# A change to a kernel

A Trainium2 kernel in Tile for eight cores. Each change is traced through the code before it is run; then its result is given, and at the end why.

## The reference

~~~python
import numpy as np
import jax
import jax.numpy as jnp
def _softmax(x, axis=-1):
    return jax.nn.softmax(x, axis=axis)
def _gelu(x):
    return jax.nn.gelu(x, approximate=True)
def _silu(x):
    return jax.nn.silu(x)
def _sigmoid(x):
    return jax.nn.sigmoid(x)
def _layernorm(x, axis=-1, eps=1e-05):
    m = jnp.mean(x, axis=axis, keepdims=True)
    v = jnp.var(x, axis=axis, keepdims=True)
    return (x - m) / jnp.sqrt(v + eps)
def _scatter_add(tgt, idx, src, axis=0):
    return tgt.at[idx].add(src)
def _segment_sum(src, seg, n):
    return jax.ops.segment_sum(src, seg, n)
kernel_name = 'mk_cond_resid_d1_seqx_r2_73e926'
def setup_float32(seed: int=0):
    np.random.seed(seed)
    _w = jnp.asarray
    def _rec_inputs():
        import jax
        import jax.numpy as jnp
        _rk = jax.random.key(0)
        x = 0.0001044 + 1 * jax.random.normal(jax.random.fold_in(_rk, 1), (16, 512, 512), jnp.float32)
        _lenS = 512 - jax.random.randint(jax.random.fold_in(_rk, 7), (16,), 0, max(1, 512 // 4) + 1, jnp.int32)
        _lenS2 = 512 - jax.random.randint(jax.random.fold_in(_rk, 8), (16,), 0, max(1, 512 // 4) + 1, jnp.int32)
        cond_1024 = 0.00141218 + 0.997886 * jax.random.normal(jax.random.fold_in(_rk, 11), (16, 512), jnp.float32)
        return (x, cond_1024)
    x, cond_1024 = _rec_inputs()
    def _L0_cond_setup():
        import jax, jax.numpy as jnp
        import numpy as np
        B, T, C = (64, 256, 512)
        key = jax.random.key(0)
        ks = jax.random.split(key, 17)
        s_in = 1.0 / np.sqrt(C)
        def lin(kw, kb, fan_in):
            s = 1.0 / np.sqrt(fan_in)
            W = jax.random.uniform(kw, (C, fan_in), jnp.float32, -s, s)
            b = jax.random.uniform(kb, (C,), jnp.float32, -s, s)
            return (W, b)
        Wxz, bxz = lin(ks[0], ks[1], C)
        Whz, bhz = lin(ks[2], ks[3], C)
        Wxr, bxr = lin(ks[4], ks[5], C)
        Whr, bhr = lin(ks[6], ks[7], C)
        Wxh, bxh = lin(ks[8], ks[9], C)
        Whh, bhh = lin(ks[10], ks[11], C)
        Whq, bhq = lin(ks[12], ks[13], C)
        X = jax.random.normal(ks[14], (B, T, C), jnp.float32)
        h0 = jax.random.normal(ks[15], (B, C), jnp.float32)
        return {'X': X, 'h0': h0, 'Wxz': Wxz, 'bxz': bxz, 'Whz': Whz, 'bhz': bhz, 'Wxr': Wxr, 'bxr': bxr, 'Whr': Whr, 'bhr': bhr, 'Wxh': Wxh, 'bxh': bxh, 'Whh': Whh, 'bhh': bhh, 'Whq': Whq, 'bhq': bhq}
    _L0_cond_all = _L0_cond_setup()
    _L0_cond_in = {k: v for k, v in _L0_cond_all.items() if k in ('Wxz', 'bxz', 'Whz', 'bhz', 'Wxr', 'bxr', 'Whr', 'bhr', 'Wxh', 'bxh', 'Whh', 'bhh', 'Whq', 'bhq')}
    del _L0_cond_all
    return {'x': x, 'cond_1024': cond_1024, 'L0_cond_Wxz': _L0_cond_in['Wxz'], 'L0_cond_bxz': _L0_cond_in['bxz'], 'L0_cond_Whz': _L0_cond_in['Whz'], 'L0_cond_bhz': _L0_cond_in['bhz'], 'L0_cond_Wxr': _L0_cond_in['Wxr'], 'L0_cond_bxr': _L0_cond_in['bxr'], 'L0_cond_Whr': _L0_cond_in['Whr'], 'L0_cond_bhr': _L0_cond_in['bhr'], 'L0_cond_Wxh': _L0_cond_in['Wxh'], 'L0_cond_bxh': _L0_cond_in['bxh'], 'L0_cond_Whh': _L0_cond_in['Whh'], 'L0_cond_bhh': _L0_cond_in['bhh'], 'L0_cond_Whq': _L0_cond_in['Whq'], 'L0_cond_bhq': _L0_cond_in['bhq']}
def reference_float32(x, cond_1024, L0_cond_Wxz, L0_cond_bxz, L0_cond_Whz, L0_cond_bhz, L0_cond_Wxr, L0_cond_bxr, L0_cond_Whr, L0_cond_bhr, L0_cond_Wxh, L0_cond_bxh, L0_cond_Whh, L0_cond_bhh, L0_cond_Whq, L0_cond_bhq):
    import jax
    import jax.numpy as jnp
    def _L0_cond_ref(X, h0, Wxz, bxz, Whz, bhz, Wxr, bxr, Whr, bhr, Wxh, bxh, Whh, bhh, Whq, bhq):
        import jax, jax.numpy as jnp
        import numpy as np
        B, T, C = (64, 256, 512)
        Xz = jnp.einsum('btc,hc->tbh', X, Wxz) + bxz
        Xr = jnp.einsum('btc,hc->tbh', X, Wxr) + bxr
        Xh = jnp.einsum('btc,hc->tbh', X, Wxh) + bxh
        def step(H, xs):
            xz, xr, xh = xs
            Z = jax.nn.sigmoid(xz + H @ Whz.T + bhz)
            R = jax.nn.sigmoid(xr + H @ Whr.T + bhr)
            H_tilda = jnp.tanh(xh + R * H @ Whh.T + bhh)
            H_new = Z * H + (1.0 - Z) * H_tilda
            Y = H_new @ Whq.T + bhq
            return (H_new, Y)
        _, Ys = jax.lax.scan(step, h0, (Xz, Xr, Xh))
        return jnp.transpose(Ys, (1, 0, 2))
    x = x + _L0_cond_ref(x, cond_1024, L0_cond_Wxz, L0_cond_bxz, L0_cond_Whz, L0_cond_bhz, L0_cond_Wxr, L0_cond_bxr, L0_cond_Whr, L0_cond_bhr, L0_cond_Wxh, L0_cond_bxh, L0_cond_Whh, L0_cond_bhh, L0_cond_Whq, L0_cond_bhq)
    return x
_drawn_inputs = setup_float32
def setup_float32(seed=0):
    import zlib
    import numpy as np
    out = dict(_drawn_inputs(seed))
    spreads = {}
    factors = {'cond_1024': 3.353,
     'L0_cond_bxz': 22.801,
     'L0_cond_Whz': 4.098,
     'L0_cond_bhz': 24.378,
     'L0_cond_Wxr': 8.0,
     'L0_cond_bxr': 200.0,
     'L0_cond_Whr': 8.0,
     'L0_cond_bhr': 200.0,
     'L0_cond_bxh': 4.701,
     'L0_cond_bhh': 4.614}
    for name, (base, spread) in spreads.items():
        noise = np.random.default_rng([zlib.crc32(name.encode()), seed]).standard_normal(out[name].shape)
        drawn = base * np.exp(spread * noise) if base else spread * noise
        out[name] = jnp.asarray(drawn.astype(out[name].dtype))
    for name, factor in factors.items():
        out[name] = (out[name] * factor).astype(out[name].dtype)
    return out
def setup_inputs():
    return {k: jnp.asarray(v).astype(jnp.bfloat16) for k, v in setup_float32(0).items()}
def reference(**inputs):
    out = reference_float32(**{k: v.astype(jnp.float32) for k, v in inputs.items()})
    return jax.tree.map(lambda v: v.astype(jnp.bfloat16), out)
~~~

## The kernel

This version passes the check below.

~~~python
from concourse import bass, mybir
import concourse.tile as tile
BF = mybir.dt.bfloat16
F32 = mybir.dt.float32
AF = mybir.ActivationFunctionType
ALU = mybir.AluOpType
T, C = 512, 512
S = 10
L = 48
W = 32
M = W + L
NB = 2
NC = S * NB
G = 6
NT = L // G
ROWS = G * NC
GS = [6, 6, 6, 6, 6, 6, 6, 4, 2]
G0 = [sum(GS[:i]) for i in range(len(GS))]
NG = len(GS)
P = "L0_cond_"
GATES = ("r", "z", "h")
def input_shard_spec():
    ax = ("core_a", "core_b", "hbm")
    return {"x": (ax, None, None), "cond_1024": (ax, None)}
def kernel(tc, ins, outs):
    nc = tc.nc
    x, cond, out = ins["x"], ins["cond_1024"], outs[0]
    XB = T * C
    def rows_of(t, b, t0, n):
        return bass.AP(t, b * XB + t0 * C, [[L * C, S], [C, n], [1, C]])
    with (
        tc.sbuf_pool(name="const", bufs=1) as cp,
        tc.sbuf_pool(name="work", bufs=3) as wk,
        tc.psum_pool(name="ps", bufs=1) as ps,
    ):
        warm = cp.tile([128, C], BF, name="warm")
        nc.vector.memset(warm[:], 0.0)
        ident = cp.tile([128, 128], BF, name="ident")
        nc.gpsimd.memset(ident[:], 1.0)
        nc.gpsimd.affine_select(
            out=ident[:], in_=ident[:], compare_op=ALU.is_equal, fill=0.0, base=0,
            pattern=[[-1, 128]], channel_multiplier=1,
        )
        xn = [cp.tile([128, C], BF, name=f"xn{i}") for i in range(NT)]
        xe = cp.tile([64, C], BF, name="xe")
        small = cp.tile([32, 128], BF, name="small")
        wnat = {}
        def load_x(eng, i):
            for b in range(NB):
                eng.dma_start(out=xn[i][60 * b:60 * b + 60, :], in_=rows_of(x, b, G * i, G))
        def load_w(n):
            t = cp.tile([128, 4, C], BF, name="wn_" + n)
            nc.sync.dma_start(out=t[:], in_=ins[P + n].rearrange("(a p) c -> p a c", p=128))
            wnat[n] = t
        load_x(nc.scalar, 0)
        load_x(nc.scalar, 1)
        for i, n in enumerate(("bxr", "bxz", "bxh", "bhr", "bhz", "bhh")):
            nc.gpsimd.dma_start(out=small[4 * i:4 * i + 4, :], in_=ins[P + n].rearrange("(a p) -> a p", p=128))
        nc.gpsimd.dma_start(out=small[24:32, :], in_=cond.rearrange("b (a p) -> b a p", p=128))
        for n in ("Wxr", "Wxz", "Wxh", "Whr", "Whz", "Whh"):
            load_w(n)
        for i in range(2, NT):
            load_x(nc.sync, i)
        for b in range(NB):
            nc.sync.dma_start(out=xe[W * b:W * b + W, :], in_=x[b, L * S:T, :])
        load_w("Whq")
        wps = ps.tile([128, C], F32, tag="q1", name="wps")
        for i in range(7):
            nc.tensor.matmul(wps[:], warm[:, 0:128], warm[:], start=True, stop=True)
        junk = cp.tile([128, 8], BF, name="junk")
        nc.scalar.activation(junk[:], warm[:, 0:8], AF.Sigmoid)
        comb = cp.tile([32, 20], BF, name="comb")
        nc.gpsimd.memset(comb[:], 0.0)
        for lo, hi, base in ((0, 20, -12), (0, 12, 0)):
            nc.gpsimd.affine_select(
                out=comb[:, lo:hi], in_=comb[:, lo:hi], compare_op=ALU.not_equal, fill=1.0, base=base,
                pattern=[[-1, hi - lo]], channel_multiplier=1,
            )
        sel = cp.tile([128, 128], BF, name="sel")
        nc.gpsimd.affine_select(
            out=sel[:], in_=ident[:], compare_op=ALU.not_equal, fill=1.0, base=-ROWS,
            pattern=[[0, 128]], channel_multiplier=1,
        )
        xy = cp.tile([128, NG + 1, C], BF, name="xy")
        for g in range(NG + 1):
            if g == NG or GS[g] < G:
                nc.gpsimd.memset(xy[:, g, :], 0.0)
        for b in range(NB):
            nc.sync.dma_start(out=xy[W * b:W * b + W, NG, :], in_=x[b, 0:W, :])
        nc.sync.dma_start(
            out=xy[ROWS:ROWS + 1, :, :],
            in_=bass.AP(ins[P + "bhq"], 0, [[0, 1], [0, NG + 1], [1, C]]),
        )
        for g, n in enumerate(GS):
            for b in range(NB):
                nc.sync.dma_start(out=xy[S * n * b:S * n * b + S * n, g, :], in_=rows_of(x, b, W + G0[g], n))
        TAGS = ["pr0", "pr1", "pz0", "pz1", "ph0", "ph1", "q0", "q1"]
        Q = ["q0", "q1"]
        rot = [0, 0]
        def ps_any(shape, dt, q=False):
            tags = Q if q else TAGS
            tag = tags[rot[q] % len(tags)]
            rot[q] += 1
            return ps.tile(shape, dt, tag=tag, name="pst")
        def evac(o, i, eng):
            if eng == "act":
                nc.scalar.activation(o, i, AF.Copy)
            else:
                nc.vector.tensor_copy(o, i)
        wT = {n: cp.tile([128, 4, C], BF, name="wT_" + n) for n in ("Wxr", "Wxz", "Wxh", "Whr", "Whz", "Whh", "Whq")}
        def trans_w(n):
            for q in range(4):
                p2 = ps_any([128, C], BF)
                for a in range(4):
                    nc.tensor.transpose(p2[:, 128 * a:128 * a + 128], wnat[n][:, a, 128 * q:128 * q + 128], ident[:])
                evac(wT[n][:, q, :], p2[:], "act" if q % 2 else "dve")
        def trans_w_part(n, k):
            p2 = ps_any([128, C], BF, q=True)
            for a in range(4):
                nc.tensor.transpose(p2[:, 128 * a:128 * a + 128], wnat[n][:, a, 128 * k:128 * k + 128], ident[:])
            return lambda eng="act": evac(wT[n][:, k, :], p2[:], eng)
        xT = [cp.tile([128, 4, ROWS if i < NT else 64], BF, name=f"xT{i}") for i in range(NT + 1)]
        def trans_x(i, q=True):
            src, rows = (xn[i], ROWS) if i < NT else (xe, 64)
            p2 = ps_any([128, 4, 128], BF, q=q)
            for k in range(4):
                nc.tensor.transpose(p2[:, k, 0:rows], src[0:rows, 128 * k:128 * k + 128], ident[0:rows, 0:rows])
            return lambda eng="act": evac(xT[i][:], p2[:, :, 0:rows], eng)
        xp = {g: cp.tile([128, L, 4, NC + NB], BF, name="xp_" + g) for g in GATES}
        bias = cp.tile([128, 3, 4], F32, name="bias")
        def proj(g, m, i, q=True):
            gi = GATES.index(g)
            n = "Wx" + g
            if i < NT:
                pp = ps_any([128, G, S, NB], F32, q=q)
                mv = lambda k: xT[i][:, k, :].rearrange("p (b k j) -> p j k b", k=S, j=G)
                o = xp[g][:, G * i:G * i + G, m, 0:NC]
                src = pp[:].rearrange("p j k b -> p j (k b)")
            else:
                pp = ps_any([128, W, NB], F32, q=q)
                mv = lambda k: xT[i][:, k, :].rearrange("p (b j) -> p j b", b=NB)
                o = xp[g][:, 0:W, m, NC:NC + NB]
                src = pp[:]
            for k in range(4):
                nc.tensor.matmul(pp[:], wT[n][:, k, 128 * m:128 * m + 128], mv(k), start=(k == 0), stop=(k == 3))
            def fin(eng="act"):
                if eng == "act":
                    nc.scalar.activation(o, src, AF.Identity, bias=bias[:, gi, m:m + 1])
                else:
                    nc.vector.tensor_scalar(o, src, bias[:, gi, m:m + 1], None, op0=ALU.add)
            return fin
        rows_g = [NC * n for n in GS] + [NB * W]
        hist = [cp.tile([128, 4, 128], BF, name=f"hist{g}") for g in range(NG + 1)]
        for g in range(NG + 1):
            nc.gpsimd.memset(hist[g][:, :, rows_g[g]:128], 0.0)
        recv = [nc.dram_tensor(f"recv{g}", [8, rows_g[g], C], BF) for g in range(NG + 1)]
        recv = [r.ap() if hasattr(r, "ap") else r for r in recv]
        yt = [cp.tile([rows_g[g], C], BF, name=f"y{g}") for g in range(NG + 1)]
        def y_part(g, q4):
            sl = slice(128 * q4, 128 * q4 + 128)
            py = ps_any([128, 128], F32, q=True)
            nc.tensor.matmul(py[:], sel[0:ROWS + 1, :], xy[0:ROWS + 1, g, sl], start=True, stop=False)
            for k in range(4):
                nc.tensor.matmul(py[:], hist[g][:, k, :], wT["Whq"][:, k, sl], start=False, stop=(k == 3))
            def fin(eng="act"):
                evac(yt[g][:, sl], py[0:rows_g[g], :], eng)
                if q4 == 3:
                    send_y(g)
            return fin
        def send_y(g):
            rc = recv[g][:, :, :]
            sem = cc.sems[g]
            inc = cc.remote_dma_broadcast_einops(rc, yt[g][:], remote_sem=sem, repeat="R p f -> S R p f")
            cc.wait_inc(sem, inc, acquire=[rc])
            if g < NG:
                n = GS[g]
                dst = bass.AP(out, (W + G0[g]) * C, [[XB, 8 * NB], [L * C, S], [1, n * C]])
                src = bass.AP(rc.tensor, 0, [[S * n * C, 8 * NB], [n * C, S], [1, n * C]])
            else:
                dst = bass.AP(out, 0, [[XB, 8 * NB], [1, W * C]])
                src = bass.AP(rc.tensor, 0, [[W * C, 8 * NB], [1, W * C]])
            nc.sync.dma_start(out=dst, in_=src)
        fill = []
        for i in range(2, NT + 1):
            units = [(0, G * i, proj, (g, m, i)) for g in GATES for m in range(4)]
            tx = (0, G * i, trans_x, (i,))
            fill = (fill[:-1] + [tx] + fill[-1:] if fill else []) + units
        for k in range(4):
            fill.append((0, M, trans_w_part, ("Whq", k)))
        for g in [NG] + list(range(NG)):
            t = W if g == NG else W + G0[g] + GS[g]
            for q4 in range(4):
                fill.append((t + 1, 2 * M, y_part, (g, q4)))
        def take(j):
            if fill and fill[0][0] <= j:
                f = fill.pop(0)
                assert j + 1 < f[1], (j, f[1], f[3])
                return f[2](*f[3])
            return None
        st = {}
        def xin(j, g, h):
            c, off = (j, 0) if j < L else (j - L, NB)
            return xp[g][:, c, 2 * h:2 * h + 2, off:off + NC]
        def seed(j, g):
            tiles = [ps.tile([128, 2, NC], F32, tag=f"p{g}{h}", name="p" + g) for h in range(2)]
            for h in range(2):
                nc.tensor.matmul(tiles[h][:], ident[:], xin(j, g, h), start=True, stop=False)
            st[g] = tiles
        def mms(pt2, n, ms, kh, src, last=False):
            for m in ms:
                for k in range(2):
                    nc.tensor.matmul(
                        pt2[m // 2][:, m % 2, :],
                        wT[n][:, 2 * kh + k, 128 * m:128 * m + 128], src[:, k, :],
                        start=False, stop=(last and k == 1 and m % 2 == 1),
                    )
        def half(tag, name):
            return [wk.tile([128, 2, NC], BF, tag=f"{tag}{h}", name=name) for h in range(2)]
        LO, HI = (0, 1), (2, 3)
        def step(j, H, hooks=(None, None, None)):
            pr = st["r"]
            if hooks[0]:
                hooks[0]()
                seed(j, "r")
                pr = st["r"]
                mms(pr, "Whr", LO, 0, H[0])
                mms(pr, "Whr", LO, 1, H[1], last=True)
            elif st["full"]:
                mms(pr, "Whr", LO, 0, st["A"][0])
                mms(pr, "Whr", LO, 1, st["A"][1], last=True)
            else:
                mms(pr, "Whr", LO, 1, st["A"][1])
                mms(pr, "Whr", LO, 0, H[0], last=True)
            mms(pr, "Whr", HI, 0, H[0])
            mms(pr, "Whr", HI, 1, H[1], last=True)
            R, RH = half("R", "R"), half("RH", "RH")
            for h in range(2):
                nc.scalar.activation(R[h][:], pr[h][:], AF.Sigmoid)
            for h in range(2):
                nc.vector.tensor_tensor(RH[h][:], R[h][:], H[h][:], op=ALU.mult)
            if hooks[1]:
                hooks[1]()
                seed(j, "z")
            pz = st["z"]
            for ms in (LO, HI):
                mms(pz, "Whz", ms, 0, H[0])
                mms(pz, "Whz", ms, 1, H[1], last=True)
            Z, Zc, ZH = half("Z", "Z"), half("Zc", "Zc"), half("ZH", "ZH")
            for h in range(2):
                nc.scalar.activation(Z[h][:], pz[h][:], AF.Sigmoid)
                nc.scalar.activation(Zc[h][:], pz[h][:], AF.Sigmoid, scale=-1.0)
            for h in range(2):
                nc.vector.tensor_tensor(ZH[h][:], Z[h][:], H[h][:], op=ALU.mult)
            if hooks[2]:
                hooks[2]()
                seed(j, "h")
            ph = st["h"]
            mms(ph, "Whh", LO, 0, RH[0])
            mms(ph, "Whh", HI, 0, RH[0])
            mms(ph, "Whh", LO, 1, RH[1], last=True)
            mms(ph, "Whh", HI, 1, RH[1], last=True)
            more = j + 1 < M
            if more:
                seed(j + 1, "r")
            f1 = take(j)
            full = not (fill and fill[0][0] <= j)
            if more:
                seed(j + 1, "z")
                if full:
                    mms(st["r"], "Whr", LO, 0, ZH[0])
                mms(st["r"], "Whr", LO, 1, ZH[1])
            TT, A = half("T", "T"), half("A", "A")
            for h in range(2):
                nc.scalar.activation(TT[h][:], ph[h][:], AF.Tanh)
            Hn = half("H", "Hn")
            for h in range(2):
                nc.vector.tensor_tensor(A[h][:], TT[h][:], Zc[h][:], op=ALU.mult)
            for h in range(2):
                nc.vector.tensor_tensor(Hn[h][:], A[h][:], ZH[h][:], op=ALU.add)
            st["A"], st["full"] = A, full
            f2 = take(j)
            if more:
                seed(j + 1, "h")
            for f in (f1, f2):
                if f:
                    f()
            for h in range(2):
                if j < W:
                    nc.gpsimd.tensor_copy(
                        hist[NG][:, 2 * h:2 * h + 2, 0:NB * W].rearrange("p a (b j) -> p a b j", b=NB)[:, :, :, j],
                        Hn[h][:, :, 0:NB],
                    )
                else:
                    g = max(i for i in range(NG) if G0[i] <= j - W)
                    nc.gpsimd.tensor_copy(
                        hist[g][:, 2 * h:2 * h + 2, 0:rows_g[g]].rearrange("p a (b k j) -> p a b k j", b=NB, k=S)[:, :, :, :, j - W - G0[g]],
                        Hn[h][:].rearrange("p a (k b) -> p a b k", b=NB),
                    )
            return Hn
        with tc.collective(
            replica_groups=[list(range(8))], sems=NG + 1,
            shared_outs=[r[:, :, :] for r in recv],
        ) as cc:
            E = mybir.EngineType
            with tc.manual_schedule(engines={E.PE, E.Activation, E.DVE, E.Pool}):
                trans_x(0, q=False)("dve")
                pt = ps_any([128, 20], F32)
                nc.tensor.matmul(pt[:], small[:], comb[:], start=True, stop=True)
                nc.vector.tensor_copy(bias[:].rearrange("p g a -> p (g a)"), pt[:, 0:12])
                H = half("H", "H0")
                for h in range(2):
                    nc.vector.memset(H[h][:], 0.0)
                    nc.vector.tensor_copy(
                        H[h][:, :, 0:NB].rearrange("p a b -> p b a"),
                        pt[:, 12:20].rearrange("p (b a) -> p b a", b=NB)[:, :, 2 * h:2 * h + 2],
                    )
                trans_x(1, q=False)("act")
                for g in GATES:
                    trans_w("Wx" + g)
                    for m in range(4):
                        for i in (0, 1):
                            proj(g, m, i, q=False)("act" if i else "dve")
                trans_x(2, q=False)("act")
                st["r"] = None
                H = step(0, H, [lambda g=g: trans_w("Wh" + g) for g in ("r", "z", "h")])
                for j in range(1, M):
                    H = step(j, H)
                n = 0
                while fill:
                    n += 1
                    f = fill.pop(0)
                    f[2](*f[3])("act" if n % 2 else "dve")
~~~

## The check

Each version is built for the chip and then run in the instruction-level simulator with its race detector on. The run must end, and the outputs must be finite and agree with the reference within bounds. A version can fail by a data race, a semaphore race, a deadlock, NaN or inf, wrong values, a read of memory that it has not written, or a refusal by the build. The simulator fills memory that was never written with NaN and refuses most reads of bytes that still belong to an earlier tile. Tile gives a tile its slot at its first write; tiles of one tag take their slots in the order in which the code first writes them, while other ready work may be reordered; a deadlock over slots is found when the kernel is built.

## Change 1, to the kernel above

~~~diff
--- before.py
+++ after.py
@@ -31,6 +31,7 @@
     with (
         tc.sbuf_pool(name="const", bufs=1) as cp,
         tc.sbuf_pool(name="work", bufs=3) as wk,
+        tc.sbuf_pool(name="xt", bufs=3) as xtp,
         tc.psum_pool(name="ps", bufs=1) as ps,
     ):
         warm = cp.tile([128, C], BF, name="warm")
@@ -43,21 +44,28 @@
         )
         xn = [cp.tile([128, C], BF, name=f"xn{i}") for i in range(NT)]
         xe = cp.tile([64, C], BF, name="xe")
-        small = cp.tile([32, 128], BF, name="small")
+        small = {g: cp.tile([16 if g == "r" else 8, 128], BF, name="small_" + g) for g in GATES}
         wnat = {}
         def load_x(eng, i):
             for b in range(NB):
                 eng.dma_start(out=xn[i][60 * b:60 * b + 60, :], in_=rows_of(x, b, G * i, G))
         def load_w(n):
-            t = cp.tile([128, 4, C], BF, name="wn_" + n)
+            t = cp.tile([128, 4, C], BF, name="wn_" + n) if n != "Whq" else wnat["Wxr"]
             nc.sync.dma_start(out=t[:], in_=ins[P + n].rearrange("(a p) c -> p a c", p=128))
             wnat[n] = t
+        def load_small(eng, g, n, row):
+            src = cond.rearrange("b (a p) -> b a p", p=128) if n == "cond" else ins[P + n].rearrange("(a p) -> a p", p=128)
+            eng.dma_start(out=small[g][row:row + (8 if n == "cond" else 4), :], in_=src)
+        load_w("Wxr")
         load_x(nc.scalar, 0)
-        load_x(nc.scalar, 1)
-        for i, n in enumerate(("bxr", "bxz", "bxh", "bhr", "bhz", "bhh")):
-            nc.gpsimd.dma_start(out=small[4 * i:4 * i + 4, :], in_=ins[P + n].rearrange("(a p) -> a p", p=128))
-        nc.gpsimd.dma_start(out=small[24:32, :], in_=cond.rearrange("b (a p) -> b a p", p=128))
-        for n in ("Wxr", "Wxz", "Wxh", "Whr", "Whz", "Whh"):
+        load_x(nc.sync, 1)
+        load_small(nc.scalar, "r", "bxr", 0)
+        load_small(nc.scalar, "r", "bhr", 4)
+        load_small(nc.gpsimd, "r", "cond", 8)
+        for g in ("z", "h"):
+            load_small(nc.gpsimd, g, "bx" + g, 0)
+            load_small(nc.gpsimd, g, "bh" + g, 4)
+        for n in ("Wxz", "Wxh", "Whr", "Whz", "Whh"):
             load_w(n)
         for i in range(2, NT):
             load_x(nc.sync, i)
@@ -69,18 +77,30 @@
             nc.tensor.matmul(wps[:], warm[:, 0:128], warm[:], start=True, stop=True)
         junk = cp.tile([128, 8], BF, name="junk")
         nc.scalar.activation(junk[:], warm[:, 0:8], AF.Sigmoid)
-        comb = cp.tile([32, 20], BF, name="comb")
+        comb = cp.tile([16, 12], BF, name="comb")
         nc.gpsimd.memset(comb[:], 0.0)
-        for lo, hi, base in ((0, 20, -12), (0, 12, 0)):
+        for hi, base in ((12, -4), (4, 0)):
             nc.gpsimd.affine_select(
-                out=comb[:, lo:hi], in_=comb[:, lo:hi], compare_op=ALU.not_equal, fill=1.0, base=base,
-                pattern=[[-1, hi - lo]], channel_multiplier=1,
+                out=comb[:, 0:hi], in_=comb[:, 0:hi], compare_op=ALU.not_equal, fill=1.0, base=base,
+                pattern=[[-1, hi]], channel_multiplier=1,
             )
-        sel = cp.tile([128, 128], BF, name="sel")
-        nc.gpsimd.affine_select(
-            out=sel[:], in_=ident[:], compare_op=ALU.not_equal, fill=1.0, base=-ROWS,
-            pattern=[[0, 128]], channel_multiplier=1,
-        )
+        sels = {}
+        for n in sorted(set(GS)) + [0]:
+            t = cp.tile([128, 128], BF, name=f"sel{n}")
+            nc.gpsimd.memset(t[:], 0.0)
+            if n:
+                r = NC * n
+                nc.gpsimd.tensor_copy(
+                    t[:, 0:r].rearrange("p (j b k) -> p j b k", j=n, b=NB),
+                    ident[:, 0:r].rearrange("p (b k j) -> p j b k", b=NB, k=S),
+                )
+            else:
+                nc.gpsimd.tensor_copy(t[:, 0:NB * W], ident[:, 0:NB * W])
+            nc.gpsimd.affine_select(
+                out=t[:], in_=t[:], compare_op=ALU.not_equal, fill=1.0, base=-ROWS,
+                pattern=[[0, 128]], channel_multiplier=1,
+            )
+            sels[n] = t
         xy = cp.tile([128, NG + 1, C], BF, name="xy")
         for g in range(NG + 1):
             if g == NG or GS[g] < G:
@@ -119,28 +139,31 @@
             for a in range(4):
                 nc.tensor.transpose(p2[:, 128 * a:128 * a + 128], wnat[n][:, a, 128 * k:128 * k + 128], ident[:])
             return lambda eng="act": evac(wT[n][:, k, :], p2[:], eng)
-        xT = [cp.tile([128, 4, ROWS if i < NT else 64], BF, name=f"xT{i}") for i in range(NT + 1)]
+        xT = {}
         def trans_x(i, q=True):
             src, rows = (xn[i], ROWS) if i < NT else (xe, 64)
+            xT[i] = xtp.tile([128, 4, rows], BF, tag="xT", name="xT")
             p2 = ps_any([128, 4, 128], BF, q=q)
             for k in range(4):
                 nc.tensor.transpose(p2[:, k, 0:rows], src[0:rows, 128 * k:128 * k + 128], ident[0:rows, 0:rows])
             return lambda eng="act": evac(xT[i][:], p2[:, :, 0:rows], eng)
-        xp = {g: cp.tile([128, L, 4, NC + NB], BF, name="xp_" + g) for g in GATES}
+        xp = {g: cp.tile([128, L, 4, NB, S + 1], BF, name="xp_" + g) for g in GATES}
         bias = cp.tile([128, 3, 4], F32, name="bias")
+        def proj2(g, m, i):
+            fins = [proj(g, m + d, i) for d in range(2)]
+            return lambda eng="act": [f(eng) for f in fins]
         def proj(g, m, i, q=True):
             gi = GATES.index(g)
             n = "Wx" + g
             if i < NT:
-                pp = ps_any([128, G, S, NB], F32, q=q)
-                mv = lambda k: xT[i][:, k, :].rearrange("p (b k j) -> p j k b", k=S, j=G)
-                o = xp[g][:, G * i:G * i + G, m, 0:NC]
-                src = pp[:].rearrange("p j k b -> p j (k b)")
+                pp = ps_any([128, G, NB, S], F32, q=q)
+                mv = lambda k: xT[i][:, k, :].rearrange("p (b k j) -> p j b k", k=S, j=G)
+                o = xp[g][:, G * i:G * i + G, m, :, 0:S]
             else:
                 pp = ps_any([128, W, NB], F32, q=q)
                 mv = lambda k: xT[i][:, k, :].rearrange("p (b j) -> p j b", b=NB)
-                o = xp[g][:, 0:W, m, NC:NC + NB]
-                src = pp[:]
+                o = xp[g][:, 0:W, m, :, S]
+            src = pp[:]
             for k in range(4):
                 nc.tensor.matmul(pp[:], wT[n][:, k, 128 * m:128 * m + 128], mv(k), start=(k == 0), stop=(k == 3))
             def fin(eng="act"):
@@ -153,12 +176,12 @@
         hist = [cp.tile([128, 4, 128], BF, name=f"hist{g}") for g in range(NG + 1)]
         for g in range(NG + 1):
             nc.gpsimd.memset(hist[g][:, :, rows_g[g]:128], 0.0)
-        recv = [nc.dram_tensor(f"recv{g}", [8, rows_g[g], C], BF) for g in range(NG + 1)]
-        recv = [r.ap() if hasattr(r, "ap") else r for r in recv]
+        recv = [cp.tile([rows_g[g], 8, C], BF, name=f"recv{g}") for g in range(NG + 1)]
         yt = [cp.tile([rows_g[g], C], BF, name=f"y{g}") for g in range(NG + 1)]
         def y_part(g, q4):
             sl = slice(128 * q4, 128 * q4 + 128)
             py = ps_any([128, 128], F32, q=True)
+            sel = sels[GS[g] if g < NG else 0]
             nc.tensor.matmul(py[:], sel[0:ROWS + 1, :], xy[0:ROWS + 1, g, sl], start=True, stop=False)
             for k in range(4):
                 nc.tensor.matmul(py[:], hist[g][:, k, :], wT["Whq"][:, k, sl], start=False, stop=(k == 3))
@@ -168,29 +191,30 @@
                     send_y(g)
             return fin
         def send_y(g):
-            rc = recv[g][:, :, :]
+            rc = recv[g]
             sem = cc.sems[g]
-            inc = cc.remote_dma_broadcast_einops(rc, yt[g][:], remote_sem=sem, repeat="R p f -> S R p f")
-            cc.wait_inc(sem, inc, acquire=[rc])
+            inc = cc.remote_dma_broadcast_einops(rc[:], yt[g][:], remote_sem=sem, repeat="R p f -> S p R f")
+            cc.wait_inc(sem, inc, acquire=[rc[:]])
             if g < NG:
-                n = GS[g]
-                dst = bass.AP(out, (W + G0[g]) * C, [[XB, 8 * NB], [L * C, S], [1, n * C]])
-                src = bass.AP(rc.tensor, 0, [[S * n * C, 8 * NB], [n * C, S], [1, n * C]])
-            else:
-                dst = bass.AP(out, 0, [[XB, 8 * NB], [1, W * C]])
-                src = bass.AP(rc.tensor, 0, [[W * C, 8 * NB], [1, W * C]])
-            nc.sync.dma_start(out=dst, in_=src)
+                parts = [(NC * j + S * b, S, b * XB + (W + G0[g] + j) * C, L * C) for j in range(GS[g]) for b in range(NB)]
+            else:
+                parts = [(W * b, W, b * XB, C) for b in range(NB)]
+            for i, (p0, n, off, step) in enumerate(parts):
+                e = nc.scalar if g == NG - 1 and i % 2 else nc.sync
+                e.dma_start(out=bass.AP(out, off, [[step, n], [NB * XB, 8], [1, C]]), in_=rc[p0:p0 + n, :, :])
         fill = []
-        for i in range(2, NT + 1):
-            units = [(0, G * i, proj, (g, m, i)) for g in GATES for m in range(4)]
-            tx = (0, G * i, trans_x, (i,))
-            fill = (fill[:-1] + [tx] + fill[-1:] if fill else []) + units
+        for i in range(1, NT + 1):
+            if i < NT:
+                units = [(0, G * i, proj, (g, m, i)) for g in GATES[(i == 1):] for m in range(4)]
+            else:
+                units = [(0, G * i, proj2, (g, m, i)) for g in GATES for m in (0, 2)]
+            fill += units
         for k in range(4):
             fill.append((0, M, trans_w_part, ("Whq", k)))
         for g in [NG] + list(range(NG)):
             t = W if g == NG else W + G0[g] + GS[g]
             for q4 in range(4):
-                fill.append((t + 1, 2 * M, y_part, (g, q4)))
+                fill.append((t, 2 * M, y_part, (g, q4)))
         def take(j):
             if fill and fill[0][0] <= j:
                 f = fill.pop(0)
@@ -199,12 +223,12 @@
             return None
         st = {}
         def xin(j, g, h):
-            c, off = (j, 0) if j < L else (j - L, NB)
-            return xp[g][:, c, 2 * h:2 * h + 2, off:off + NC]
+            c, off = (j, 0) if j < L else (j - L, 1)
+            return xp[g][:, c, 2 * h:2 * h + 2, :, off:off + S]
         def seed(j, g):
             tiles = [ps.tile([128, 2, NC], F32, tag=f"p{g}{h}", name="p" + g) for h in range(2)]
             for h in range(2):
-                nc.tensor.matmul(tiles[h][:], ident[:], xin(j, g, h), start=True, stop=False)
+                nc.tensor.matmul(tiles[h][:].rearrange("p m (b k) -> p m b k", b=NB), ident[:], xin(j, g, h), start=True, stop=False)
             st[g] = tiles
         def mms(pt2, n, ms, kh, src, last=False):
             for m in ms:
@@ -237,7 +261,7 @@
             for h in range(2):
                 nc.scalar.activation(R[h][:], pr[h][:], AF.Sigmoid)
             for h in range(2):
-                nc.vector.tensor_tensor(RH[h][:], R[h][:], H[h][:], op=ALU.mult)
+                nc.vector.tensor_tensor(RH[h][:], R[h][:], H[h], op=ALU.mult)
             if hooks[1]:
                 hooks[1]()
                 seed(j, "z")
@@ -250,7 +274,7 @@
                 nc.scalar.activation(Z[h][:], pz[h][:], AF.Sigmoid)
                 nc.scalar.activation(Zc[h][:], pz[h][:], AF.Sigmoid, scale=-1.0)
             for h in range(2):
-                nc.vector.tensor_tensor(ZH[h][:], Z[h][:], H[h][:], op=ALU.mult)
+                nc.vector.tensor_tensor(ZH[h][:], Z[h][:], H[h], op=ALU.mult)
             if hooks[2]:
                 hooks[2]()
                 seed(j, "h")
@@ -263,7 +287,13 @@
             if more:
                 seed(j + 1, "r")
             f1 = take(j)
-            full = not (fill and fill[0][0] <= j)
+            ready = sum(f[0] <= j for f in fill)
+            f0 = trans_x(j // G + 2) if j % G == 1 and j // G + 2 <= NT else None
+            two = ready and (j < L or ready > 5 or j > M - 4)
+            full = not two
+            if not f1 and more:
+                pk = ps_any([128, C], F32, q=True)
+                nc.tensor.matmul(pk[:], warm[:, 0:128], warm[:], start=True, stop=True)
             if more:
                 seed(j + 1, "z")
                 if full:
@@ -272,29 +302,30 @@
             TT, A = half("T", "T"), half("A", "A")
             for h in range(2):
                 nc.scalar.activation(TT[h][:], ph[h][:], AF.Tanh)
-            Hn = half("H", "Hn")
+            if j < W:
+                Hn = [t[:] for t in half("H", "Hn")]
+            else:
+                g = max(i for i in range(NG) if G0[i] <= j - W)
+                c0 = NC * (j - W - G0[g])
+                Hn = [hist[g][:, 2 * h:2 * h + 2, c0:c0 + NC] for h in range(2)]
             for h in range(2):
                 nc.vector.tensor_tensor(A[h][:], TT[h][:], Zc[h][:], op=ALU.mult)
             for h in range(2):
-                nc.vector.tensor_tensor(Hn[h][:], A[h][:], ZH[h][:], op=ALU.add)
+                nc.vector.tensor_tensor(Hn[h], A[h][:], ZH[h][:], op=ALU.add)
             st["A"], st["full"] = A, full
-            f2 = take(j)
+            f2 = take(j) if two else None
             if more:
                 seed(j + 1, "h")
+            if f0:
+                f0("dve")
             for f in (f1, f2):
                 if f:
                     f()
-            for h in range(2):
-                if j < W:
+            if j < W:
+                for h in range(2):
                     nc.gpsimd.tensor_copy(
                         hist[NG][:, 2 * h:2 * h + 2, 0:NB * W].rearrange("p a (b j) -> p a b j", b=NB)[:, :, :, j],
-                        Hn[h][:, :, 0:NB],
-                    )
-                else:
-                    g = max(i for i in range(NG) if G0[i] <= j - W)
-                    nc.gpsimd.tensor_copy(
-                        hist[g][:, 2 * h:2 * h + 2, 0:rows_g[g]].rearrange("p a (b k j) -> p a b k j", b=NB, k=S)[:, :, :, :, j - W - G0[g]],
-                        Hn[h][:].rearrange("p a (k b) -> p a b k", b=NB),
+                        Hn[h][:, :, 0:NC:S],
                     )
             return Hn
         with tc.collective(
@@ -303,24 +334,31 @@
         ) as cc:
             E = mybir.EngineType
             with tc.manual_schedule(engines={E.PE, E.Activation, E.DVE, E.Pool}):
-                trans_x(0, q=False)("dve")
-                pt = ps_any([128, 20], F32)
-                nc.tensor.matmul(pt[:], small[:], comb[:], start=True, stop=True)
-                nc.vector.tensor_copy(bias[:].rearrange("p g a -> p (g a)"), pt[:, 0:12])
-                H = half("H", "H0")
+                trans_w("Wxr")
+                trans_x(0, q=False)("act")
+                pt = ps_any([128, 12], F32)
+                nc.tensor.matmul(pt[:], small["r"][:], comb[:], start=True, stop=True)
+                nc.vector.tensor_copy(bias[:, 0, :], pt[:, 0:4])
+                H = [t[:] for t in half("H", "H0")]
                 for h in range(2):
-                    nc.vector.memset(H[h][:], 0.0)
+                    nc.vector.memset(H[h], 0.0)
                     nc.vector.tensor_copy(
-                        H[h][:, :, 0:NB].rearrange("p a b -> p b a"),
-                        pt[:, 12:20].rearrange("p (b a) -> p b a", b=NB)[:, :, 2 * h:2 * h + 2],
+                        H[h][:, :, 0:NC:S].rearrange("p a b -> p b a"),
+                        pt[:, 4:12].rearrange("p (b a) -> p b a", b=NB)[:, :, 2 * h:2 * h + 2],
                     )
+                for m in range(4):
+                    proj("r", m, 0, q=False)("act" if m % 2 else "dve")
                 trans_x(1, q=False)("act")
-                for g in GATES:
+                for m in range(4):
+                    proj("r", m, 1, q=False)("act" if m % 2 else "dve")
+                for gi in (1, 2):
+                    g = GATES[gi]
                     trans_w("Wx" + g)
+                    pt = ps_any([128, 4], F32)
+                    nc.tensor.matmul(pt[:], small[g][:], comb[0:8, 0:4], start=True, stop=True)
+                    nc.vector.tensor_copy(bias[:, gi, :], pt[:])
                     for m in range(4):
-                        for i in (0, 1):
-                            proj(g, m, i, q=False)("act" if i else "dve")
-                trans_x(2, q=False)("act")
+                        proj(g, m, 0, q=False)("act" if m % 2 else "dve")
                 st["r"] = None
                 H = step(0, H, [lambda g=g: trans_w("Wh" + g) for g in ("r", "z", "h")])
                 for j in range(1, M):
~~~

### Trace

1. Hunks in order.
   - A pool `xt` with 3 buffers is added.
   - `small` becomes three tiles. `load_w("Whq")` takes the tile `wnat["Wxr"]`, and the load order and queues change.
   - `comb` shrinks to [16,12]. `sel` becomes four tiles `sels[n]` with permuted columns.
   - `xT` rotates in tag "xT". `xp` becomes [128,48,4,2,11] in (b k) order, and `proj2` is added.
   - `recv` moves to SBUF tiles [rows,8,C], and `send_y` stores row blocks.
   - `fill` begins at i=1 without the transposes, and y units become ready one step earlier.
   - `seed` and `xin` follow the new column order. `H` becomes an AP.
   - `step` gains `f0`, `two` and a filler matmul `pk`. `Hn` is written straight into `hist` for j >= 32.
   - The preamble is reordered.

2. Space, in bytes per partition.
   - warm 1024, ident 256, xn 8192, xe 1024, small 768 and six weight tiles 24576 give 35840.
   - junk, comb and bias take 128 padded, sels 1024 and xy 10240, giving 47232.
   - wT 28672, xT 2880 and xp 3 x 8448 = 25344 give 104128.
   - hist 10240, recv 10 x 8192 = 81920 and yt 10240 give 206528.
   - work is 16 tags x 3 x 80, padded to 96, so 4608. The total is 211136.
   - The Trainium skill's SBUF page gives about 208 KiB usable. It fits by about 1,700 bytes.

3. Bias and initial state. `small["r"]` holds bxr in rows 0-3, bhr in 4-7 and cond in 8-15. `comb` with base -4 puts row r at column r-4, and with base 0 puts rows 0-3 at columns 0-3. Columns 0-3 are therefore bxr+bhr and columns 4-11 are cond. `comb[0:8, 0:4]` serves z and h. `H[h][:, :, 0:NC:S]` selects columns 0 and 10, which are k=0 of both batches. Correct.

4. Do the output rows agree? `hist[g]` column is 20*j+10*b+k. `sels[n]` at column (j b k) copies ident's column (b k j), and `xy` row is S*n*b + k*n + j, so each residual row meets its own output row. Row 120 is filled with ones against bhq. In `send_y`, partition 20*j+10*b+k goes to `b * XB + (W + G0[g] + j) * C` with step L*C over k, and the 8 cores step by NB*XB. These indices agree.

5. Does the filler meet its deadlines? Two units go per step in steps 0-44. The eight i=1 units run in steps 0-3, below 6. i=2 runs in steps 4-9, i=3 in 10-15, on to i=7 in 34-39. The six `proj2` units run in 40-42 and Whq in 43-44. `trans_x` runs at j=1,7,...,37 for i=2,...,8, before each first use. Slot 0 passes from xT[0] to xT[3] at j=7, after its last reader in the preamble. xT[4] replaces xT[1] at j=13, last read at step 3. No assertion fires.

6. Could the two q slots lock? At j=1, f1 takes one tile, `f0` another and f2 a third, which reuses f1's. Its first matmul waits for f1's evacuation on ScalarE. That evacuation follows only the Tanh and f1's own matmuls, none of which needs f2. With `proj2` at step 40 there are four tiles; the third waits for the first's `fin`, which likewise depends on nothing behind it on PE. `pk` has no reader and is released after its matmul. There is no cycle.

7. `Hn` in `hist`: DVE writes columns c0 to c0+20, disjoint from the Pool memset of the padding. The next step reads it as the moving operand and through DVE. y of group g starts at j=t at the earliest, after step t-1 wrote the last column. The `full` switch keeps both halves: full adds ZH0, ZH1, A0 and A1; otherwise ZH1, A1 and H[0]. Sound.

8. The shared weight tile. The line is `t = cp.tile(...) if n != "Whq" else wnat["Wxr"]`, followed at once by `nc.sync.dma_start(out=t[:], in_=ins[P + n]...)`. Where is `load_w("Whq")` called? The diff does not touch that call: it still stands after the `xe` loads, ahead of the `wps` matmuls. The readers, `trans_w("Wxr")`, stand far below inside `tc.collective`.

9. Is there an order that saves Wxr? Tile derives dependences from the order in which accesses are traced: load Wxr, load Whq (a write after a write on the same bytes), then the transposes. The second DMA waits for the first, and the transposes read after the second. The first load thus has no reader at all. `manual_schedule` keeps the order of the engines' instructions and does not move the DMA past readers traced later. No second load of Wxr is printed.

10. Consequence: `wT["Wxr"]` holds Whq transposed, on every schedule. `proj("r", ...)` feeds x @ Whq.T + bias into every reset gate. `trans_w_part("Whq", k)` still reads the right bytes, so the output projection is unharmed. All values stay finite, and the accesses are ordered, so neither a race nor a never-written read arises.

11. Does it show in the output? Wxr is scaled by 8, giving a preactivation spread near 8 x 0.58 = 4.6; Whq unscaled gives 0.58 with unrelated numbers. The r biases spread near 7, so part of the gates stay saturated on the right side, but roughly a fifth would flip. That shifts R*H by about 0.14, the Whh product by about 0.08, and the output by a few hundredths, beside bf16 rounding of a few thousandths. The bounds are not printed, which leaves some chance that the shift falls inside them.

12. Weighing: the indices, filler deadlines, slots and space close. The overwritten Wxr tile is certain on every schedule and makes the reset gate use the wrong matrix. The forecast is finite but wrong values; the remaining doubt is how loose the bounds are for a gate with large biases.

Verdict before the run: it gives wrong values (chance of passing: 11 in 100).

### Result

The version gave wrong values.

~~~text
AssertionError: relative error 2.743916e-02 > 2e-2
assert 0.027439159928057674 < 0.02
~~~

## Trying a fix

Steps 8 to 10 found it: the Whq load overwrites the Wxr tile before its transposes, so every reset gate is wrong. That gives the relative error 2.743916e-02 against 2e-2. The load must follow `trans_w("Wxr")`; a separate tile of 4096 bytes exceeds step 2's spare of about 1,700.

~~~diff
--- before.py
+++ after.py
@@ -72,5 +72,4 @@
         for b in range(NB):
             nc.sync.dma_start(out=xe[W * b:W * b + W, :], in_=x[b, L * S:T, :])
-        load_w("Whq")
         wps = ps.tile([128, C], F32, tag="q1", name="wps")
         for i in range(7):
@@ -336,4 +335,5 @@
             with tc.manual_schedule(engines={E.PE, E.Activation, E.DVE, E.Pool}):
                 trans_w("Wxr")
+                load_w("Whq")
                 trans_x(0, q=False)("act")
                 pt = ps_any([128, 12], F32)
~~~

The Whq load is now traced after all 16 transposes that read Wxr, so it waits for them, and the Whq transposes at steps 43 and 44 wait for it. The space total is unchanged. SyncE is outside the manual schedule, all input loads are traced earlier, and PE needs nothing from this load before those steps, so no cycle arises. The remaining doubt is a smaller numerical fault hidden under the same error. Chance of passing: 93 in 100.

The patched version passed the check.

The run confirms that moving the one load suffices and that no numerical fault above the bound lay behind it; the patched version was not run on a chip. The patch cures the fault: `load_w("Whq")` becomes a write after the transposes that read Wxr. It adds only the wait that sharing the tile needs, and keeps the sharing and the rest of the change.

## Why change 1 failed

Tile takes the order of accesses to a tile as they are traced, and keeps a wrong order as faithfully as a right one. Before change 1, Whq had its own tile `wn_Whq`, which made the early call harmless. A chip would compute the same wrong gates, because the program itself asks for them.

The trace in hindsight. Steps 8 to 10 decided it: the unchanged call site, the shared tile, and the transposes traced after both loads. The byte total 211136, the unit schedule (i=7 in steps 34 to 39, `proj2` in 40 to 42) and the `comb` columns recount correctly. Step 11's share of flipped gates and its output shift were a guess, with no bound printed to set it against; the result settles that doubt. The patched version keeps the indices, space and filler order of steps 2 to 7, and it passed with them. The trace named no second fault.

To carry over. When a change lets a later load reuse another tensor's tile, find where that load is called, including lines the diff leaves alone, and check that it is traced after the last read of the old contents; Tile will keep a wrong order without complaint.
